# A change to a kernel

A Trainium2 kernel in raw Bass. Each change is traced through the code before it is run; then its result is given, and at the end why.

## The inputs

From the reference program:

~~~python
kernel_name = 'mk_flamingo_gated_d4_seqx_r8_41e615'
~~~

The reference program's inputs, by name, type and shape:

~~~text
x: float32 [4, 256, 256]
ctx_1024: float32 [4, 256, 128]
fside_BxSx2_0: float32 [4, 256, 2]
fside_BxS2xS2_0: float32 [4, 256, 256]
g_xattn: float32 [4]
g_ffn: float32 [4]
L0_xattn_in_proj_w: float32 [256, 128]
L0_xattn_conv_w: float32 [256, 4]
L0_xattn_conv_b: float32 [256]
L0_xattn_x_proj_w: float32 [40, 256]
L0_xattn_dt_proj_w: float32 [256, 8]
L0_xattn_dt_proj_b: float32 [256]
L0_xattn_A_log: float32 [256, 16]
L0_xattn_D: float32 [256]
L0_ffn_A: float32 [8, 64, 256]
L0_ffn_B: float32 [8, 256, 64]
L0_ffn_Wr: float32 [8, 256]
L0_ffn_br: float32 [8]
L1_xattn_Wq: float32 [256, 2048]
L1_xattn_Wk: float32 [128, 2048]
L1_xattn_Wv: float32 [128, 2048]
L1_xattn_Wo: float32 [2048, 256]
L1_xattn_gq: float32 [128]
L1_xattn_gk: float32 [128]
L1_ffn_w_gate: float32 [1024, 256]
L1_ffn_w_up: float32 [1024, 256]
L1_ffn_w_down: float32 [256, 1024]
L2_xattn_Wq: float32 [256, 256]
L2_xattn_Wkv: float32 [128, 512]
L2_xattn_Wout: float32 [256, 256]
L2_xattn_bout: float32 [256]
L2_ffn_gate_w: float32 [8, 256]
L2_ffn_w_up: float32 [8, 1024, 256]
L2_ffn_w_down: float32 [8, 256, 512]
L3_ffn_gate_w: float32 [256, 768]
L3_ffn_up_w: float32 [256, 768]
L3_ffn_down_w: float32 [768, 256]
L3_ffn_gate_scale: float32 [768]
L3_ffn_up_scale: float32 [768]
L3_ffn_down_scale: float32 [256]
~~~

## The kernel

This version passes the check below. Parts that the changes do not touch are left out, as marked.

~~~python
from contextlib import ExitStack
import numpy as np
import concourse.bass as bass
from concourse import mybir
ALU = mybir.AluOpType
ACT = mybir.ActivationFunctionType
AX = mybir.AxisListType
F32 = mybir.dt.float32
BF16 = mybir.dt.bfloat16
F16 = mybir.dt.float16
P = 128
NB, SEQ, DM = 4, 256, 256
NT = NB * SEQ // P
NTOK = NB * SEQ
DC = DM // P
CTX = 128
HALF = 512
LN_EPS = 1e-5
ROUND = 1.5 * 2.0 ** 23
# ... lines 20 to 29 left out
class Core:
    def __init__(self, nc, ctx, dram):
        self.nc, self.dram = nc, dram
        sb = lambda name, shape, dt=F32: ctx.enter_context(nc.sbuf_tensor(name, shape, dt))
        self.X = sb("X", [P, NT, DM])
# ... lines 35 to 37 left out
        self.meanvar = sb("meanvar", [P, NT, 2])
        self.rstd = sb("rstd", [P, NT])
        self.ident = sb("ident", [P, P])
        self.identh = sb("identh", [P, P], BF16)
        self.ones = sb("ones", [P, P])
        self.eps = sb("eps", [P, 1])
        self.gates = sb("gates", [P, 8])
        self.bank = ctx.enter_context(nc.psum_tensor("bank", [P, 8, HALF], F32))
        self.past = []
# ... lines 47 to 52 stand in the diff
        self.low_bias, self.low_rank8 = sb("low_bias", [P, 8]), sb("low_rank8", [P, 8])
        self.low_select = sb("low_select", [8, HALF], BF16)
        self.low_in = self.nc.alloc_semaphore(name="low_in")
    def hold_ternary(self, ctx):
        sb = lambda name, shape, dt=F32: ctx.enter_context(self.nc.sbuf_tensor(name, shape, dt))
# ... lines 58 to 60 left out
        sb = lambda name, shape, dt=F32: ctx.enter_context(self.nc.sbuf_tensor(name, shape, dt))
# ... lines 62 to 71 left out
        sb = lambda name, shape, dt=F32: ctx.enter_context(self.nc.sbuf_tensor(name, shape, dt))
        self.wup, self.wdn = sb("wup", [P, 8, DC * 2 * HALF]), sb("wdn", [P, 8, HALF // P * DM])
    def hold_rounded(self, ctx):
        sb = lambda name, shape, dt=F32: ctx.enter_context(self.nc.sbuf_tensor(name, shape, dt))
# ... lines 76 to 83 left out
class Stage:
    def __init__(self, core, name):
        self.core, self.nc, self.name = core, core.nc, name
        self.semaphores = []
    def __enter__(self):
        self.stack = ExitStack()
        self.stack.__enter__()
        self.stats_done = self.sem("stats_done")
        self.aggr_done = self.sem("aggr_done")
        self.root_done = self.sem("root_done")
        self.rstd_done = self.sem("rstd_done")
# ... lines 95 to 101 left out
    def sb(self, name, shape, dt=F32):
        return self.stack.enter_context(self.nc.sbuf_tensor(f"{self.name}_{name}", shape, dt))
    def sem(self, name):
        self.semaphores.append(self.nc.alloc_semaphore(name=f"{self.name}_{name}"))
        return self.semaphores[-1]
    def look_ahead(self):
        self.ahead_stats, self.ahead_aggr, self.ahead_root = (self.sem(n) for n in ("ahead_stats", "ahead_aggr", "ahead_root"))
    def ahead_stats_of(self, dve, tiles):
        c = self.core
        for t in tiles:
            dve.bn_stats(c.stats[:, t, :], c.X[:, t, :]).then_inc(self.ahead_stats, 1)
    def ahead_aggr_of(self, dve, tiles):
        c = self.core
# ... lines 115 to 123 stand in the diff
    def ahead_reciprocal(self, dve, h):
        cols = slice(h * NT // 2, (h + 1) * NT // 2)
        dve.wait_ge(self.ahead_root, h + 1)
        dve.reciprocal(self.core.rstd[:, cols], self.core.rstd[:, cols])
    def normalise_vector(self, dve):
        c = self.core
        for t in range(NT):
            dve.tensor_scalar(c.xn[:, t, :], c.X[:, t, :], c.meanvar[:, t, 0:1], c.rstd[:, t:t + 1],
                              ALU.subtract, ALU.mult).then_inc(self.xn_ready, 1)
    def norm_vector(self, dve, complete=None):
        c = self.core
        halves = [range(h * NT // 2, (h + 1) * NT // 2) for h in range(2)]
        for h, tiles in enumerate(halves):
            if complete is not None:
                complete(h)
            for t in tiles:
                dve.bn_stats(c.stats[:, t, :], c.X[:, t, :]).then_inc(self.stats_done, 1)
            for t in tiles:
                dve.wait_ge(self.stats_done, t + 1)
                dve.bn_aggr(c.meanvar[:, t, :], c.stats[:, t, :]).then_inc(self.aggr_done, 1)
        for h, tiles in enumerate(halves):
            cols = slice(tiles[0], tiles[-1] + 1)
            dve.wait_ge(self.root_done, h + 1)
            dve.reciprocal(c.rstd[:, cols], c.rstd[:, cols]).then_inc(self.rstd_done, 1)
            dve.wait_ge(self.rstd_done, h + 1)
            for t in tiles:
                dve.tensor_scalar(c.xn[:, t, :], c.X[:, t, :], c.meanvar[:, t, 0:1], c.rstd[:, t:t + 1],
                                  ALU.subtract, ALU.mult).then_inc(self.xn_ready, 1)
# ... lines 152 to 159 left out
    def norm_root_half(self, act, h):
        c = self.core
        cols = slice(h * NT // 2, (h + 1) * NT // 2)
        act.wait_ge(self.aggr_done, (h + 1) * NT // 2)
        act.activation(c.rstd[:, cols], c.meanvar[:, cols, 1], ACT.Sqrt, bias=c.eps[:, 0:1]).then_inc(self.root_done, 1)
    def norm_root(self, act):
        for h in range(2):
            self.norm_root_half(act, h)
    def norm_bring(self, act):
        c = self.core
        for h in range(2):
            act.wait_ge(self.turned, 4 * (h + 1))
            for k in range(DC):
                act.copy(c.xnT[:, k, h * HALF:(h + 1) * HALF], c.bank[:, 2 * k + h, :]).then_inc(self.xnT_ready, 1)
    def norm_scalar(self, act):
        self.norm_root(act)
        self.norm_bring(act)
# ... lines 177 to 185 left out
def stage_ssm(core):
    nc, d = core.nc, core.dram
    NS, TAPS, DR = 16, 4, 8
    CC = 2
# ... lines 190 to 196 left out
    with core.stage("ssm") as s:
        s.look_ahead()
        w_in, ctxT = s.sb("w_in", [P, CC * P]), s.sb("ctxT", [P, NTOK])
# ... lines 200 to 229 left out
        S = {n: s.sem(n) for n in names}
        b_in = [s.sem(f"b_in{r}") for r in range(NROW)]
        bank = core.bank
        gate = core.gates[:, 0:1]
        DT_BANK = (0, 6)
        two = lambda a: a.rearrange("p (h n) -> p h n", h=2)
# ... lines 236 to 245 left out
        with nc.Block() as block:
            @block.sync
            def _(sp):
                sp.dma_start(w_in[:, :], d["l0x_in"]).then_inc(S["in_s"], 16)
                sp.dma_start(ctxT[:, :], d["ctxT"]).then_inc(S["in_s"], 16)
# ... lines 251 to 261 left out
                sp.dma_start(core.low_select[:, :].rearrange("p (e r) -> p e r", e=8),
# ... lines 263 to 268 stand in the diff
                sp.wait_ge(S["rows_ready"], 1)
# ... lines 270 to 505 left out
            def _(dve):
                steps = [0]
                def chain(ins):
                    steps[0] += 1
                    ins.then_inc(S["step"], 1)
# ... lines 511 to 516 stand in the diff
                    raw = bank[:, 2 * k:2 * k + 2, :].rearrange("p h (b n) -> p (h b) n", b=2)
                    for back in range(1, TAPS):
                        j = TAPS - 1 - back
                        late = out[:, :, back:SEQ]
                        ins = dve.scalar_tensor_tensor(late, raw[:, :, 0:SEQ - back], conv_w[:, k, j:j + 1], late, ALU.mult, ALU.add)
                        if back < TAPS - 1:
                            chain(ins)
                    ins.then_inc(S["conv_done"], 1)
                dve.wait_ge(S["x_s"], 16)
                for t in range(NT):
                    dve.bn_stats(core.stats[:, t, :], core.X[:, t, :]).then_inc(s.stats_done, 1)
                for t in range(NT):
                    dve.wait_ge(s.stats_done, t + 1)
                    dve.bn_aggr(core.meanvar[:, t, :], core.stats[:, t, :]).then_inc(s.aggr_done, 1)
# ... lines 531 to 533 left out
                for t in range(BY_POOL):
                    dve.tensor_scalar(core.xn[:, t, :], core.X[:, t, :], core.meanvar[:, t, 0:1], core.rstd[:, t:t + 1],
                                      ALU.subtract, ALU.mult).then_inc(S["z_normal"], 1)
# ... lines 537 to 619 left out
def stage_lora_moe(core):
    nc, d = core.nc, core.dram
    NE, RANK = 8, 64
    ER = NE * RANK
    JC = ER // P
    with core.stage("lora") as s:
        wA, wB, wR, bias, rank8 = core.low_A, core.low_B, core.low_R, core.low_bias, core.low_rank8
# ... lines 627 to 637 left out
        TINY = 2.0 ** -60
        EXPONENT = 0x7F800000
# ... lines 640 to 643 left out
        core.vo_in = s.sem("vo_in")
        half_in = [s.sem(f"half_in{i}") for i in range(4)]
        weighed, sized, rooted, half_ready, sizes_clear, sizes_out = (s.sem(n) for n in (
            "weighed", "sized", "rooted", "half_ready", "sizes_clear", "sizes_out"))
# ... lines 648 to 653 stand in the diff
        bank = core.bank
        lgp = bank[:, 4, 0:2 * P].rearrange("p (h j r) -> p j h r", h=2, j=4)[:, :, :, 0:NE]
        gate = core.gates[:, 4:5]
        with nc.Block() as block:
            @block.sync
            def _(sp):
# ... lines 660 to 663 left out
                sp.dma_start(core.ctxT_in, d["ctxT"]).then_inc(half_in[1], 16)
# ... lines 665 to 671 left out
            def _(pe):
# ... lines 673 to 679 left out
                last.then_inc(l_summed, 1)
# ... lines 681 to 686 stand in the diff
                    last.then_inc(h_done, 1)
# ... lines 688 to 693 left out
                def out(t):
                    pe.wait_ge(masked, 4 * (t // 4) + 4)
                    if t >= 2:
                        pe.wait_ge(added, t - 1)
# ... lines 698 to 702 left out
                pe.wait_ge(l_brought, 1)
# ... lines 704 to 709 stand in the diff
                for t in range(NT):
# ... lines 711 to 724 left out
                pe.matmul(bank[:, 6, 0:3], core.ones[:, :], rowsum[:, :], start=True, stop=True).then_inc(sums_out, 1)
                for t in range(2, NT):
                    if t == 5:
                        pe.wait_ge(weighed, 7)
                        pe.matmul(bank[:, 5, 0:12], core.ones[:, :], sizes[:, :], start=True, stop=True).then_inc(sizes_out, 1)
                    out(t)
            @block.scalar
            def _(act):
                junk = core.wvo[:, :, :].rearrange("p h n -> p (h n)")
                wk_flat, ctxT_flat = core.wk_half[:, 0, :, :].rearrange("p h n -> p (h n)"), core.ctxT_half[:, 0, :]
                def weigh(src, kind, k):
                    cols = slice(k * NTOK, (k + 1) * NTOK)
                    act.wait_ge(sizes_clear, 1)
                    await_count(act, weighed, (0, 2, 3)[kind] + k)
                    act.activation(junk[:, cols], src[:, cols], ACT.Square, scale=2.0 ** -20,
                                   accum_out=sizes[:, 4 * kind + k:4 * kind + k + 1]).then_inc(weighed, 1)
                def high(halves, src, kind, k):
                    cols = slice(k * NTOK, (k + 1) * NTOK)
                    act.activation(halves[:, cols], src[:, cols], ACT.Copy, scale=core.half_scale[:, kind:kind + 1])
                s.norm_bring(act)
                act.wait_ge(l_summed, 1)
# ... lines 746 to 751 stand in the diff
# ... lines 752 to 768 left out
                act.activation(core.half_power[:, :], size[:, :], ACT.Sqrt, scale=2.0 ** 40).then_inc(rooted, 1)
# ... lines 770 to 779 left out
            def _(dve):
                links = [0]
                def chain(ins):
                    links[0] += 1
                    ins.then_inc(chained, 1)
                    dve.wait_ge(chained, links[0])
# ... lines 786 to 791 stand in the diff
                                        bias[:, :].unsqueeze(1).unsqueeze(1).to_broadcast([P, NT // 2, 2, NE]), ALU.add))
                chain(dve.tensor_reduce(m1[:, :], lg[:, :, :], AX.X, ALU.max))
                dve.tensor_tensor(lg[:, :, :], lg[:, :, :], wide(m1[:, :]), ALU.subtract).then_inc(shifted, 1)
                dve.wait_ge(exps, 1)
                dve.tensor_reduce(total[:, :], e8[:, :, :], AX.X, ALU.add)
                chain(dve.tensor_reduce(emax[:, :], e8[:, :, :], AX.X, ALU.max))
# ... lines 798 to 800 left out
# ... lines 801 to 806 stand in the diff
                    dve.scalar_tensor_tensor(core.X[:, t, :], bank[:, O_BANK[t % 2], 0:DM], weight[:, t:t + 1], core.X[:, t, :],
                                             ALU.mult, ALU.add).then_inc(added, 1)
                def half_scales():
                    power, scale = core.half_power[:, :], core.half_scale[:, :]
# ... lines 811 to 819 left out
                def bounded(i):
# ... lines 821 to 827 left out
                def row_sum(i):
                    dve.wait_ge(raw_in[i], 16)
                    dve.tensor_reduce(rowsum[:, i:i + 1], raw[i][:, :], AX.X, ALU.add, apply_absolute_value=True).then_inc(sums, 1)
# ... lines 831 to 861 left out
def stage_attention_16(core):
    nc, d = core.nc, core.dram
    NH, HD = 16, 128
    LN_SCALE = -0.5 * float(np.log(HD))
    P_SCALE = 2.0 ** 12
    TINY = 2.0 ** -100
    EXPONENT = 0x7F800000
    with core.stage("a16") as s:
        keys, wvo, wk, ctxT, c_half = core.keys, core.wvo, core.wk_half, core.ctxT_half, core.c_half
# ... lines 871 to 876 left out
        wq_in, wq = s.sb("wq_in", [P, 2, DC * HD]), s.sb("wq", [P, 2, 2, DC * HD], F16)
# ... lines 878 to 885 left out
        bias = s.sb("bias", [P, 2, 2])
# ... lines 887 to 891 left out
        in_s, consts = s.sem("in_s"), s.sem("consts")
        wq_loaded = [s.sem(f"wq_loaded{k}") for k in range(2)]
        names = ("backs", "wq_hi", "wq_split", "xn_hi", "xn_split", "c_hi", "c_split", "wk_split", "vo_topped", "vo_sum", "vo_step", "vo_scaled", "vo_hi_ready", "vo_split",
                 "gain_done", "k_done", "k_squared", "k_brought", "k_sums", "k_logs", "k_rows", "k_spread", "key_ready", "vo_done", "vo_ready",
# ... lines 896 to 901 stand in the diff
# ... lines 902 to 911 left out
        with nc.Block() as block:
            @block.sync
            def _(sp):
# ... lines 915 to 917 left out
                sp.dma_start(gains[:, :], d["l1x_gains"]).then_inc(in_s, 16)
# ... lines 919 to 1119 left out
            def _(act):
# ... lines 1121 to 1191 left out
                def exps(n, p, j):
# ... lines 1193 to 1197 left out
                    for q in range(2):
                        last = act.activation(prob[:, j, q, :], bank[:, 2 + j, q * SEQ:(q + 1) * SEQ], ACT.Exp,
                                              scale=q_factor[:, p, 2 * j + q:2 * j + q + 1],
                                              bias=bias[:, j, q:q + 1], accum_out=total[:, j, q:q + 1])
# ... lines 1202 to 1237 left out
                unit(2 * NH - 1, 1, True, False)
# ... lines 1239 to 1244 stand in the diff
                pool.memset(pick[:, :], 0.0).then_inc(consts, 1)
# ... lines 1246 to 1256 left out
                def key_square(n):
                    cols = slice(n % 2 * HALF, (n % 2 + 1) * HALF)
# ... lines 1259 to 1289 left out
            def _(dve):
# ... lines 1291 to 1293 left out
                def vo_tops_of(k):
                    dve.wait_ge(S["vo_ready"], 2 * k + 2)
                    dve.tensor_reduce(vo_tops[:, k:k + 1], quarter(wvo_flat, k), AX.X, ALU.max,
                                      apply_absolute_value=True).then_inc(S["vo_step"], 1)
# ... lines 1298 to 1309 left out
                def xn_low(i):
                    h, c = i // DC, i % DC
                    dve.wait_ge(S["xn_hi"], i + 1)
                    cols = slice(h * HALF, (h + 1) * HALF)
# ... lines 1314 to 1454 left out
                        unit(2 * i + p, p)
# ... lines 1456 to 1465 stand in the diff
    FC = FF // P
# ... lines 1467 to 1469 left out
    with core.stage("bit") as s:
# ... lines 1471 to 1487 left out
        consts, step = s.sem("consts"), s.sem("step")
# ... lines 1489 to 1492 left out
        negated = s.sem("negated")
# ... lines 1494 to 1499 stand in the diff
        XQ_BANK = (5, 7)
        with nc.Block() as block:
# ... lines 1502 to 1506 left out
            def _(pe):
# ... lines 1508 to 1577 left out
                for t in (NT - 2, NT - 1):
                    turn_fq(t)
# ... lines 1580 to 1586 stand in the diff
                    act.copy(xqT[:, :, t * P:(t + 1) * P], half_bf(XQ_BANK[t % 2])[:, 0:DC * P].rearrange("p (c n) -> p c n", c=DC)
# ... lines 1588 to 1618 left out
                for n in range(2 * NT):
# ... lines 1620 to 1627 left out
                    if n % 2 == 1 and n >= 5:
# ... lines 1629 to 1634 stand in the diff
                pool.wait_ge(consts, 2 * 16)
# ... lines 1636 to 1644 left out
            def _(dve):
                steps = [0]
                def chain(ins):
                    steps[0] += 1
# ... lines 1649 to 1665 stand in the diff
                    dve.wait_ge(s.xn_ready, tiles[-1] + 1)
                    chain(dve.tensor_reduce(amax[:, cols], core.xn[:, cols, :], AX.X, ALU.max, apply_absolute_value=True))
                    chain(dve.tensor_scalar(amax[:, cols], amax[:, cols], EPS, None, ALU.max))
                    chain(dve.reciprocal(qscale[:, cols], amax[:, cols]))
                    chain(dve.tensor_scalar(qscale[:, cols], qscale[:, cols], QMAX, None, ALU.mult))
                    for t in tiles[0::2]:
                        for u in (t, t + 1):
                            dve.tensor_scalar(shifted[:, u % 2, :], core.xn[:, u, :], qscale[:, u:u + 1], ROUND,
                                              ALU.mult, ALU.add).then_inc(xq_shifted, 1)
                        if t == tiles[0]:
                            chain(dve.reciprocal(back[:, cols], qscale[:, cols]))
                        for u in (t, t + 1):
                            dve.wait_ge(xq_shifted, u + 1)
                            dve.tensor_scalar(xq[:, u, :], shifted[:, u % 2, :], ROUND, QMAX - 1, ALU.subtract, ALU.min
                                              ).then_inc(xq_ready, 1)
# ... lines 1681 to 1688 stand in the diff
                    dve.wait_ge(h_done, 2 * t + 2)
                    f0, f1 = fly[:, 0, :], fly[:, 1, :]
                    pair = lambda a, m: a.rearrange("p (a two b) -> p a two b", two=2, b=m * P)
                    dve.wait_ge(h_copied, t + 1)
                    chain(dve.tensor_tensor(fly[:, 0, 0:HALF], fly2[:, :], bank[:, 4, :], ALU.add))
                    dve.tensor_tensor(fly[:, 0, HALF:FF], fly2[:, :], bank[:, 4, :], ALU.subtract).then_inc(h_read, 1)
# ... lines 1695 to 1705 left out
                    dve.tensor_scalar(fq[:, t % 2, :], f0, ROUND, QMAX - 1, ALU.subtract, ALU.min).then_inc(fq_ready, 1)
                    chain(dve.tensor_tensor(back2[:, col], amax2[:, col], out_scale[:, :], ALU.mult))
                def add(t):
# ... lines 1709 to 1721 stand in the diff
    SCALE = float(HD) ** -0.5
    FREQS = (1.0, 0.01)
    PI = 3.1415925
    TURN_HI, TURN_LO = 6.28125, 2 * float(np.pi) - 6.28125
    EXPONENT = 0x7F800000
    TINY = 1e-30
    TOP = 2.0 ** 11
    XN_TOP = float(DM) ** 0.5
# ... lines 1730 to 1737 left out
    NBLOCK = NSTEP // 2
# ... lines 1739 to 1745 stand in the diff
        later = core.wdn[:, EARLY:, :].rearrange("p e n -> p (e n)")
        q_stack = later[:, 0:NQ * NTOK // 2].bitcast(F16).rearrange("p (u n) -> p u n", u=NQ)
# ... lines 1748 to 1758 stand in the diff
        values = s.sb("values", [P, NT, NH, VW])
        tops, shift = s.sb("tops", [P, 3, 2, 2 * QUAD]), s.sb("shift", [2 * QUAD, NSH, SEQ], F16)
# ... lines 1761 to 1767 stand in the diff
                 "inv_done", "attn_ready", "attn_turned", "attnT_ready", "out_done", "bias_added", "added")
        S = {n: s.sem(n) for n in names}
        placed = [s.sem(f"placed{k}") for k in range(NSH)]
        bank = core.bank
# ... lines 1772 to 1779 left out
# ... lines 1780 to 1790 stand in the diff
# ... lines 1791 to 1799 left out
# ... lines 1800 to 1807 stand in the diff
                        pe.wait_ge(S["crossed_r"], t - 2)
                    for c in range(DC):
                        pe.matmul(bank[:, t % 3, 0:DM], core.xnT[:, c, t * P:(t + 1) * P], wq[:, c, :],
# ... lines 1811 to 1950 left out
                def turn_out(t):
# ... lines 1952 to 1954 left out
                    for c in range(DC):
                        last = pe.transpose(bank[:, t % 2, c * P:(c + 1) * P], attn[:, t, c * P:(c + 1) * P], core.ident[:, :])
                    last.then_inc(S["attn_turned"], 1)
                turn_out(0)
                for t in range(NT):
                    if t + 1 < NT:
                        turn_out(t + 1)
                    pe.wait_ge(S["attnT_ready"], t + 1)
                    if t >= 2:
                        pe.wait_ge(S["added"], t - 1)
                    for c in range(DC):
                        last = pe.matmul(bank[:, 2 + t % 2, 0:DM], attnT[:, t % 2, c, :], wout[:, c, :], start=c == 0, stop=c == DC - 1)
# ... lines 1967 to 1977 stand in the diff
                    act.wait_ge(S["values_done"], t + 1)
                    act.copy(values[:, t, :, 0:HD], bank[:, 3, 0:DM].rearrange("p (h d) -> p h d", d=HD)
                             ).then_inc(S["v_ready"], 1)
                def high(t):
# ... lines 1982 to 1984 left out
                    for k in range(2):
                        src = roped[:, t % 2, k * DM:(k + 1) * DM].rearrange("p (h d) -> p h d", d=HD)
                        dst = slots[:, t % 2, k, :, 0:3 * HD].rearrange("p h (r d) -> p h r d", d=HD)
                        dst = dst[:, :, 0:2, :] if k else dst[:, :, 0:3:2, :]
# ... lines 1989 to 2043 left out
            def _(pool):
# ... lines 2045 to 2048 left out
                pool.memset(values[:, :, :, HD:VW], 1.0).then_inc(S["values_one"], 1)
# ... lines 2050 to 2057 left out
                for t in range(NT):
# ... lines 2059 to 2063 left out
                                       ).then_inc(S["roped_ready"], 1)
# ... lines 2065 to 2071 stand in the diff
                pool.tensor_tensor(core.X[:, :, :], core.X[:, :, :], bout[:, :].unsqueeze(1).to_broadcast([P, NT, DM]), ALU.add
# ... lines 2073 to 2122 stand in the diff
                def rotate(t):
# ... lines 2124 to 2195 left out
def stage_moe(core):
    nc, d = core.nc, core.dram
    NE, FF = 8, 512
# ... lines 2199 to 2202 left out
    PAIRS, TAGS = 2 * NT, 5
# ... lines 2204 to 2213 left out
        before, ones_h = s.sb("before", [P, P], BF16), s.sb("ones_h", [P, P], BF16)
        tiles, ends, bases = (s.sb(n, [P, NE]) for n in ("tiles", "ends", "bases"))
# ... lines 2216 to 2240 left out
        turn_in = s.sem("turn_in")
# ... lines 2242 to 2248 left out
        core.x_back = [s.sem(f"x_back{h}") for h in range(2)]
# ... lines 2250 to 2252 left out
        bank = core.bank
# ... lines 2254 to 2480 left out
                def chain(ins):
                    links[0] += 1
                    ins.then_inc(chained, 1)
                    dve.wait_ge(chained, links[0])
# ... lines 2485 to 2616 left out
        w_scale = [s.sb(f"w_scale{r}", [P, NT]) for r in range(2)]
        w_scale_row = [s.sb(f"w_scale_row{r}", [P, NTOK]) for r in range(2)]
        xq = [s.sb(f"xq{r}", [P, NT, wide(r)], BF16) for r in range(2)]
        wq = [s.sb(f"wq{r}", [P, NT, wide(r)], BF16) for r in range(2)]
# ... lines 2621 to 2624 left out
        w_in, c_in, step, shift_ready = s.sem("w_in"), s.sem("c_in"), s.sem("step"), s.sem("shift_ready")
# ... lines 2626 to 2631 left out
        silu_done, a_ready, a_turned, times, added = (s.sem(n) for n in (
            "silu_done", "a_ready", "a_turned", "times", "added"))
        bank = core.bank
        gate = core.gates[:, 3:4]
        shape = lambda a: a.rearrange("p (b i) n -> p b i n", b=NB)
        tiles = lambda h: slice(NT // 2 * h, NT // 2 * (h + 1))
# ... lines 2638 to 2753 left out
                def chain(ins):
                    steps[0] += 1
                    ins.then_inc(step, 1)
                    dve.wait_ge(step, steps[0])
# ... lines 2758 to 2839 left out
def stage_fp8_ffn(core):
# ... lines 2841 to 2843 left out
    with core.stage("fp8") as s:
# ... lines 2845 to 2852 left out
        gate_up, silu_done, fused, out_done, times, added = (s.sem(n) for n in (
            "gate_up", "silu_done", "fused", "out_done", "times", "added"))
        bank = core.bank
# ... lines 2856 to 2860 left out
        with nc.Block() as block:
# ... lines 2862 to 2922 left out
            def _(dve):
# ... lines 2924 to 2930 left out
                def low_part(n):
                    dve.wait_ge(f_mid, n + 1)
                    dve.tensor_tensor(part_of(2, n), f_rest[:, n % 2, :], part_of(1, n), ALU.subtract).then_inc(f_lo, 1)
# ... lines 2934 to 2944 left out
                for t in range(NT):
                    dve.wait_ge(out_done, t // 2 + 1)
                    if t >= 2:
                        dve.wait_ge(added, t - 1)
# ... lines 2949 to 2951 left out
                    dve.scalar_tensor_tensor(core.X[:, t, :], scaled[:, t % 2, :], gate, core.X[:, t, :],
                                             ALU.mult, ALU.add).then_inc(added, 1)
# ... lines 2954 to 2959 stand in the diff
            with ExitStack() as held:
                core.hold_ternary(held)
                with ExitStack() as keys:
# ... lines 2963 to 3048 left out
~~~

## The check

Each version is built for the chip and then run in the instruction-level simulator with its race detector on. The run must end, and the outputs must be finite and agree with the reference within bounds. A version can fail by a data race, a semaphore race, a deadlock, NaN or inf, wrong values, a read of memory that it has not written, or a refusal by the build. The simulator fills memory that was never written with NaN and refuses most reads of bytes that still belong to an earlier tile. The race detector takes semaphore waits and drains, with what follows from them, as order. Queue order serves between TensorE's matmuls and transposes, except in the row-tile case below; on another engine it does not order a compute instruction's write after an earlier compute instruction's read, whatever the distance. It also counts as data races, when nothing orders them, two engines on one PSUM bank and 32-partition quadrant, reads included; two matmuls from different row tiles of one tiling mode into one bank and quadrant; and two Pool instructions in which different Q7 cores both read or both write the same 16 partitions, the cores being counted from each operand's start partition. A wait on an engine's compute instruction covers its earlier compute instructions. Most reads of SBUF or PSUM bytes last written under another tensor's name are refused, padding included.

## Change 1, to the kernel above

~~~diff
--- before.py
+++ after.py
@@ -47,6 +47,13 @@
         self.xn_rows, self.x_rows = (nc.dram_tensor(n, [NTOK + P, DM], F32).ap() for n in ("moe_xn_rows", "moe_x_rows"))
         self.dump_zero = nc.alloc_semaphore(name="dump_zero")
         self.blank = sb("blank", [P, DM])
+    def hold_angles(self, ctx):
+        sb = lambda name, shape, dt=F32: ctx.enter_context(self.nc.sbuf_tensor(name, shape, dt))
+        self.turn_q, self.turn_kv, self.turn_pos = sb("turn_q", [P, DC, DM]), sb("turn_kv", [P, 2 * DM]), sb("turn_pos", [P, NT, 2])
+        self.tall = sb("tall", [P, 4])
+        self.cos8, self.sin8 = sb("cos8", [P, NT, 2, 8]), sb("sin8", [P, NT, 2, 8])
+        self.exp_scale = sb("exp_scale", [P, 1])
+        self.turn_in = self.nc.alloc_semaphore(name="turn_in")
     def hold_low_rank(self, ctx):
         sb = lambda name, shape, dt=F32: ctx.enter_context(self.nc.sbuf_tensor(name, shape, dt))
         self.low_A, self.low_B, self.low_R = sb("low_A", [P, DC, HALF]), sb("low_B", [P, HALF // P, DM]), sb("low_R", [P, DC, 32])
@@ -115,9 +122,9 @@
         for t in tiles:
             dve.wait_ge(self.ahead_stats, t + 1)
             dve.bn_aggr(c.meanvar[:, t, :], c.stats[:, t, :]).then_inc(self.ahead_aggr, 1)
-    def ahead_roots(self, act):
+    def ahead_roots(self, act, halves=range(2)):
         c = self.core
-        for h in range(2):
+        for h in halves:
             cols = slice(h * NT // 2, (h + 1) * NT // 2)
             act.wait_ge(self.ahead_aggr, (h + 1) * NT // 2)
             act.activation(c.rstd[:, cols], c.meanvar[:, cols, 1], ACT.Sqrt, bias=c.eps[:, 0:1]).then_inc(self.ahead_root, 1)
@@ -263,6 +270,9 @@
                              d["select3"][0:8, 0:8 * P].rearrange("p (e r) -> p e r", e=8)[:, :, 0:64]).then_inc(core.low_in, 16)
                 sp.dma_start(core.low_A[:, :, :], d["l0_A"].rearrange("(c p) e -> p c e", p=P)).then_inc(core.low_in, 16)
                 sp.dma_start(core.low_B[:, :, :], d["l0_B"].rearrange("(c p) e -> p c e", p=P)).then_inc(core.low_in, 16)
+                sp.dma_start(core.turn_kv[:, :], d["l2x_kv"]).then_inc(core.turn_in, 16)
+                sp.dma_start(core.turn_q[:, :, :], d["l2x_q"].rearrange("(c p) n -> p c n", p=P)).then_inc(core.turn_in, 16)
+                sp.dma_start(core.turn_pos[:, :, :], d["pos"].rearrange("(t p) k -> p t k", p=P)).then_inc(core.turn_in, 16)
                 sp.wait_ge(S["blank_set"], 1)
                 for rows in (core.xn_rows, core.x_rows):
                     sp.dma_start(rows[NTOK:NTOK + P, :], core.blank[:, :]).then_inc(core.dump_zero, 16)
@@ -511,6 +521,8 @@
                     dve.wait_ge(S["step"], steps[0])
                 dve.memset(core.ones[:, :], 1.0).then_inc(S["set_up"], 1)
                 dve.memset(core.eps[:, :], LN_EPS).then_inc(S["set_up"], 1)
+                dve.wait_ge(S["in_s"], 2 * 16)
+                dve.tensor_reduce(core.tall[:, 3:4], ctxT[:, :], AX.X, ALU.max, apply_absolute_value=True)
                 for k in range(CC):
                     dve.wait_ge(S["tapped"], k + 1)
                     out = conv[:, k, :].rearrange("p (b n) -> p b n", b=NB)
@@ -648,6 +660,16 @@
         h_done, masked, hot_ready, hot_turned, chosen_ready, spread_done, mask_ready, weight_ready, out_done, added = (
             s.sem(n) for n in ("h_done", "masked", "hot_ready", "hot_turned", "chosen_ready", "spread_done", "mask_ready",
                                "weight_ready", "out_done", "added"))
+        FREQS = (1.0, 0.01)
+        PI = 3.1415925
+        TURN_HI, TURN_LO = 6.28125, 2 * float(np.pi) - 6.28125
+        LOW, TOP = 1e-30, 2.0 ** 11
+        XN_TOP = float(DM) ** 0.5
+        bound, power, w_scale = s.sb("bound", [P, 2]), s.sb("power", [P, 2]), s.sb("w_scale", [P, 2])
+        angle, turns, trig = (s.sb(n, [P, NT, 2, 4]) for n in ("angle", "turns", "trig"))
+        tall, pos, cos8, sin8 = core.tall, core.turn_pos, core.cos8, core.sin8
+        tall_ready, bound_done, bound_read, angles_ready, trig_done = (s.sem(n) for n in (
+            "tall_ready", "bound_done", "bound_read", "angles_ready", "trig_done"))
         GROUPS = [(j, h) for h in range(2) for j in range(JC)]
         H_BANK = (0, 1, 2, 3, 5, 6, 0, 1)
         M_BANK, O_BANK = (4, 7), (2, 3)
@@ -681,6 +703,8 @@
                 def hidden(g):
                     j, h = GROUPS[g]
                     await_count(pe, masked, g - 5)
+                    if g == 5:
+                        pe.wait_ge(bound_read, 1)
                     for c in range(DC):
                         last = pe.matmul(bank[:, H_BANK[g], :], wA[:, c, j * P:(j + 1) * P], core.xnT[:, c, h * HALF:(h + 1) * HALF],
                                          start=c == 0, stop=c == DC - 1)
@@ -704,6 +728,8 @@
                 for h in range(2):
                     last = pe.transpose(bank[:, 4, h * P:(h + 1) * P], l_rows[:, h * P:(h + 1) * P], core.ident[:, :])
                 last.then_inc(logits, 1)
+                pe.wait_ge(tall_ready, 1)
+                pe.matmul(bank[:, 6, 0:2], core.ones[:, :], bound[:, :], start=True, stop=True).then_inc(bound_done, 1)
                 hidden(1)
                 hidden(2)
                 pe.wait_ge(hot_ready, 1)
@@ -746,6 +772,9 @@
                 act.copy(l_rows[:, :], bank[:, 7, 0:SEQ]).then_inc(l_brought, 1)
                 act.wait_ge(shifted, 1)
                 act.activation(e8[:, :, :], lg[:, :, :], ACT.Exp).then_inc(exps, 1)
+                act.preload_act_table_set("trig_and_small")
+                act.wait_ge(angles_ready, 1)
+                act.activation(trig[:, :, :, :], angle[:, :, :, :], ACT.Sin).then_inc(trig_done, 1)
                 act.wait_ge(hot_turned, 1)
                 for h in range(2):
                     act.copy(chosen[:, h * HALF:(h + 1) * HALF], bank[0:NE, M_BANK[h], :]).then_inc(chosen_ready, 1)
@@ -786,6 +815,23 @@
                 s.normalise_vector(dve)
                 wide = lambda a: a.unsqueeze(2).to_broadcast([P, NT, NE])
                 mid = lambda a: a.unsqueeze(1).to_broadcast([P, NT, NE])
+                dve.wait_ge(core.turn_in, 3 * 16)
+                dve.tensor_reduce(tall[:, 0:2], core.turn_q[:, :, :], AX.X, ALU.max, apply_absolute_value=True)
+                chain(dve.tensor_reduce(tall[:, 2:3], core.turn_kv[:, 0:DM], AX.X, ALU.max, apply_absolute_value=True))
+                chain(dve.tensor_tensor(bound[:, 0:1], tall[:, 0:1], tall[:, 1:2], ALU.add))
+                dve.tensor_tensor(bound[:, 1:2], tall[:, 2:3], tall[:, 3:4], ALU.mult)
+                dve.tensor_scalar(bound[:, 0:1], bound[:, 0:1], XN_TOP, None, ALU.mult).then_inc(tall_ready, 1)
+                sines = angle[:, :, 0, :].rearrange("p t (k f) -> p t k f", f=2)
+                for f in range(2):
+                    ins = dve.tensor_scalar(sines[:, :, :, f], pos[:, :, :], FREQS[f], None, ALU.mult)
+                chain(ins)
+                chain(dve.tensor_scalar(angle[:, :, 1, :], angle[:, :, 0, :], float(np.pi) / 2, None, ALU.add))
+                chain(dve.tensor_scalar(turns[:, :, :, :], angle[:, :, :, :], 0.5 / float(np.pi), ROUND, ALU.mult, ALU.add))
+                chain(dve.tensor_scalar(turns[:, :, :, :], turns[:, :, :, :], ROUND, None, ALU.subtract))
+                for c in (TURN_HI, TURN_LO):
+                    chain(dve.scalar_tensor_tensor(angle[:, :, :, :], turns[:, :, :, :], -c, angle[:, :, :, :],
+                                                   ALU.mult, ALU.add))
+                dve.tensor_scalar(angle[:, :, :, :], angle[:, :, :, :], PI, -PI, ALU.min, ALU.max).then_inc(angles_ready, 1)
                 dve.wait_ge(core.low_in, 6 * 16)
                 dve.wait_ge(logits, 1)
                 chain(dve.tensor_tensor(lg[:, :, :].rearrange("p (j h) e -> p j h e", h=2), lgp,
@@ -801,6 +847,22 @@
                 chain(dve.reciprocal(total[:, :], total[:, :]))
                 chain(dve.scalar_tensor_tensor(coef[:, :], total[:, :], 1.0 / RANK, emax[:, :], ALU.mult, ALU.mult))
                 dve.tensor_scalar(weight[:, :], coef[:, :], gate, None, ALU.mult).then_inc(weight_ready, 1)
+                dve.wait_ge(bound_done, 1)
+                dve.tensor_scalar(power[:, :], bank[:, 6, 0:2], LOW, None, ALU.max).then_inc(bound_read, 1)
+                dve.wait_ge(bound_read, 1)
+                bits = power[:, :].bitcast(mybir.dt.uint32)
+                chain(dve.tensor_scalar(bits, bits, EXPONENT, None, ALU.bitwise_and))
+                chain(dve.reciprocal(w_scale[:, :], power[:, :]))
+                dve.tensor_scalar(power[:, :], power[:, :], 1.0 / TOP, None, ALU.mult)
+                chain(dve.tensor_scalar(w_scale[:, :], w_scale[:, :], TOP, None, ALU.mult))
+                dve.wait_ge(trig_done, 1)
+                by_kind = lambda a, kind: a[:, :, kind, :].rearrange("p t (k two) -> p t k two", two=2)
+                for kind in range(2):
+                    by = w_scale[:, kind:kind + 1]
+                    for e in range(2):
+                        dve.tensor_scalar(by_kind(cos8, kind)[:, :, :, e], trig[:, :, 1, :], by, None, ALU.mult)
+                        dve.tensor_scalar(by_kind(sin8, kind)[:, :, :, e], trig[:, :, 0, :], by, (-1.0, 1.0)[e], ALU.mult, ALU.mult)
+                dve.scalar_tensor_tensor(core.exp_scale[:, :], power[:, 0:1], float(8) ** -0.5, power[:, 1:2], ALU.mult, ALU.mult)
                 def add(t):
                     dve.wait_ge(out_done, t + 1)
                     dve.wait_ge(weight_ready, 1)
@@ -896,6 +958,7 @@
                  "added", "q_done", "q_squared", "q_ready", "q_sums", "q_logs", "q_rows", "q_turned", "q_factors", "s_done", "top", "bias_ready",
                  "exp_done", "inv_ready", "p_ready", "p_turned", "hi_ready", "pT_ready", "mix_done", "mix_hi_ready", "mix_ready", "out_done", "rounded", "tern_done")
         S = {n: s.sem(n) for n in names}
+        s.look_ahead()
         bank = core.bank
         gate = core.gates[:, 1:2]
         RING, PAIRS = 3, NH // 2
@@ -1239,6 +1302,8 @@
                 mix_high(2 * NH - 1, 0)
                 high_part(2 * NH - 1, 1)
                 mix_high(2 * NH - 1, 1)
+                act.preload_act_table_set("sqrt_and_others")
+                s.ahead_roots(act, range(1))
             @block.gpsimd
             def _(pool):
                 pool.memset(ln_scale[:, :], LN_SCALE).then_inc(consts, 1)
@@ -1456,10 +1521,14 @@
                 unit(2 * NH - 2, 0, later=False)
                 unit(2 * NH - 1, 1, later=False)
                 mix_low(2 * NH - 1, 0)
+                dve.wait_ge(S["added"], 2)
+                s.ahead_stats_of(dve, range(NT // 2))
                 bring(2 * NH - 1, 1)
+                s.ahead_aggr_of(dve, range(NT // 2))
                 mix_low(2 * NH - 1, 1)
                 for j in range(2):
                     add(1, j)
+                s.ahead_reciprocal(dve, 0)
 def stage_bitnet(core):
     nc, d = core.nc, core.dram
     FF = 1024
@@ -1494,6 +1563,7 @@
         up_done, h_copied = s.sem("up_done"), s.sem("h_copied")
         h_done, h_read, fq_ready, fq_turned, fqT_ready, out_done, added = (s.sem(n) for n in (
             "h_done", "h_read", "fq_ready", "fq_turned", "fqT_ready", "out_done", "added"))
+        s.look_ahead()
         bank = core.bank
         gate = core.gates[:, 5:6]
         half_bf = lambda b: bank[:, b, :].bitcast(BF16)
@@ -1580,7 +1650,9 @@
                     down(t)
             @block.scalar
             def _(act):
-                s.norm_root(act)
+                act.wait_ge(s.aggr_done, NT // 2)
+                act.activation(core.rstd[:, NT // 2:NT], core.meanvar[:, NT // 2:NT, 1], ACT.Sqrt, bias=core.eps[:, 0:1]
+                               ).then_inc(s.root_done, 1)
                 act.preload_act_table_set("silu_and_others")
                 def bring_xq(t):
                     act.wait_ge(xq_turned, t + 1)
@@ -1629,6 +1701,8 @@
                         bring_fq(n // 2 - 2)
                 bring_fq(NT - 2)
                 bring_fq(NT - 1)
+                act.preload_act_table_set("sqrt_and_others")
+                s.ahead_roots(act)
             @block.gpsimd
             def _(pool):
                 core.clear_past()
@@ -1649,17 +1723,18 @@
                     ins.then_inc(step, 1)
                     dve.wait_ge(step, steps[0])
                 halves = [range(h * NT // 2, (h + 1) * NT // 2) for h in range(2)]
-                for tiles in halves:
-                    for t in tiles:
+                def second_statistics():
+                    for t in halves[1]:
                         dve.bn_stats(core.stats[:, t, :], core.X[:, t, :]).then_inc(s.stats_done, 1)
-                    for t in tiles:
-                        dve.wait_ge(s.stats_done, t + 1)
+                    for i, t in enumerate(halves[1]):
+                        dve.wait_ge(s.stats_done, i + 1)
                         dve.bn_aggr(core.meanvar[:, t, :], core.stats[:, t, :]).then_inc(s.aggr_done, 1)
                 def quantize(h, tiles):
                     cols = slice(tiles[0], tiles[-1] + 1)
-                    dve.wait_ge(s.root_done, h + 1)
-                    dve.reciprocal(core.rstd[:, cols], core.rstd[:, cols]).then_inc(s.rstd_done, 1)
-                    dve.wait_ge(s.rstd_done, h + 1)
+                    if h == 1:
+                        dve.wait_ge(s.root_done, 1)
+                        dve.reciprocal(core.rstd[:, cols], core.rstd[:, cols]).then_inc(s.rstd_done, 1)
+                        dve.wait_ge(s.rstd_done, 1)
                     for t in tiles:
                         dve.tensor_scalar(core.xn[:, t, :], core.X[:, t, :], core.meanvar[:, t, 0:1], core.rstd[:, t:t + 1],
                                           ALU.subtract, ALU.mult).then_inc(s.xn_ready, 1)
@@ -1681,8 +1756,9 @@
                         if t == tiles[0]:
                             chain(dve.tensor_scalar(gback[:, cols], back[:, cols], wback[:, 0:1], None, ALU.mult))
                             dve.tensor_scalar(uback[:, cols], back[:, cols], wback[:, 1:2], None, ALU.mult).then_inc(xq_scaled, 1)
-                for h, tiles in enumerate(halves):
-                    quantize(h, tiles)
+                quantize(0, halves[0])
+                second_statistics()
+                quantize(1, halves[1])
                 dve.wait_ge(xq_scaled, 2)
                 chain(dve.tensor_scalar(out_scale[:, :], wback[:, 2:3], gate, 1.0 / 32, ALU.mult, ALU.mult))
                 def butterflies(t):
@@ -1709,13 +1785,23 @@
                     dve.wait_ge(out_done, t + 1)
                     dve.scalar_tensor_tensor(core.X[:, t, :], bank[:, 6, 0:DM], back2[:, t:t + 1], core.X[:, t, :],
                                              ALU.mult, ALU.add).then_inc(added, 1)
+                def statistics(t):
+                    dve.wait_ge(added, t + 1)
+                    s.ahead_stats_of(dve, range(t, t + 1))
                 for t in range(NT):
                     if t >= 3:
                         add(t - 3)
                     await_count(dve, fq_ready, t)
                     butterflies(t)
+                    if t >= 3:
+                        statistics(t - 3)
+                s.ahead_aggr_of(dve, range(NT // 2))
                 for t in range(NT - 3, NT):
                     add(t)
+                    statistics(t)
+                s.ahead_aggr_of(dve, range(NT // 2, NT))
+                for h in range(2):
+                    s.ahead_reciprocal(dve, h)
 def stage_attention_32(core):
     nc, d = core.nc, core.dram
     NH, HD = 32, 8
@@ -1739,7 +1825,7 @@
     NSH = 4
     with core.stage("a32") as s:
         s.look_ahead()
-        wq, wkv, wout = s.sb("wq", [P, DC, DM]), s.sb("wkv", [P, 2 * DM]), s.sb("wout", [P, DC, DM])
+        wq, wkv, wout = core.turn_q, core.turn_kv, s.sb("wout", [P, DC, DM])
         later = core.wup[:, EARLY:, :].rearrange("p e n -> p (e n)")
         prob = later[:, 0:6 * 4 * SEQ].rearrange("p (f k n) -> p f k n", f=6, k=4)
         k_stack = later[:, 6 * 4 * SEQ:].bitcast(F16).rearrange("p (u n) -> p u n", u=NQ)
@@ -1748,11 +1834,7 @@
         ctxT = later[:, NQ * NTOK // 2:]
         bout = s.sb("bout", [P, DM])
         ident16 = s.sb("ident16", [P, P], F16)
-        tall = s.sb("tall", [P, 4])
-        bound, power, w_scale, exp_scale = s.sb("bound", [P, 2]), s.sb("power", [P, 2]), s.sb("w_scale", [P, 2]), s.sb("exp_scale", [P, 1])
-        pos = s.sb("pos", [P, NT, 2])
-        angle, turns, trig = (s.sb(n, [P, NT, 2, 4]) for n in ("angle", "turns", "trig"))
-        cos8, sin8 = s.sb("cos8", [P, NT, 2, HD]), s.sb("sin8", [P, NT, 2, HD])
+        cos8, sin8, exp_scale = core.cos8, core.sin8, core.exp_scale
         straight, crossed = s.sb("straight", [P, 2, 2 * DM]), s.sb("crossed", [P, 2, 2 * DM])
         roped = s.sb("roped", [P, 2, 2 * DM])
         slots = s.sb("slots", [P, 2, 2, NH, ROWS], F16)
@@ -1761,7 +1843,7 @@
         outT = s.sb("outT", [P, 2, SEQ])
         inverse, attn = s.sb("inverse", [P, 2, 2, QUAD]), s.sb("attn", [P, NT, DM])
         attnT = s.sb("attnT", [P, 2, DC, P])
-        names = ("w_in", "pos_in", "step", "angles_ready", "trig_done", "tall_ready", "bounded", "ident16_ready",
+        names = ("w_in", "ctx_in", "ident16_ready",
                  "slots_clear", "values_one", "banks_clear", "qk_done", "values_done", "crossed_r", "roped_ready",
                  "hi_ready", "lo_ready", "v_ready", "turned32", "q_stacked", "k_stacked", "found", "top_done", "experts_in",
                  "top_turned", "shift_ready", "st_done", "exp_done", "av_done", "outT_ready", "quad_turned",
@@ -1780,11 +1862,8 @@
         with nc.Block() as block:
             @block.sync
             def _(sp):
-                sp.dma_start(wkv[:, :], d["l2x_kv"]).then_inc(S["w_in"], 16)
-                sp.dma_start(ctxT[:, :], d["ctxT"]).then_inc(S["w_in"], 16)
-                sp.dma_start(pos[:, :, :], d["pos"].rearrange("(t p) k -> p t k", p=P)).then_inc(S["pos_in"], 16)
-                for dst, n in ((wq, "l2x_q"), (wout, "l2x_out")):
-                    sp.dma_start(dst[:, :, :], d[n].rearrange("(c p) n -> p c n", p=P)).then_inc(S["w_in"], 16)
+                sp.dma_start(ctxT[:, :], d["ctxT"]).then_inc(S["ctx_in"], 16)
+                sp.dma_start(wout[:, :, :], d["l2x_out"].rearrange("(c p) n -> p c n", p=P)).then_inc(S["w_in"], 16)
                 sp.dma_start(bout[:, :], d["l2x_bout"].partition_broadcast(P)).then_inc(S["w_in"], 16)
                 for n in range(NBLOCK):
                     b, u = n // (NQ // 2), 2 * (n % (NQ // 2))
@@ -1800,8 +1879,7 @@
             @block.tensor
             def _(pe):
                 s.norm_tensor(pe)
-                pe.wait_ge(S["tall_ready"], 1)
-                pe.matmul(bank[:, 7, 0:2], core.ones[:, :], bound[:, :], start=True, stop=True).then_inc(S["bounded"], 1)
+                pe.wait_ge(S["ctx_in"], 16)
                 pe.wait_ge(s.xnT_ready, 4)
                 def project(t):
                     if t >= 3:
@@ -1967,11 +2045,8 @@
                     last.then_inc(S["out_done"], 1)
             @block.scalar
             def _(act):
-                s.norm_scalar(act)
                 act.copy(ident16[:, :], core.ident[:, :]).then_inc(S["ident16_ready"], 1)
-                act.preload_act_table_set("trig_and_small")
-                act.wait_ge(S["angles_ready"], 1)
-                act.activation(trig[:, :, :, :], angle[:, :, :, :], ACT.Sin).then_inc(S["trig_done"], 1)
+                s.norm_bring(act)
                 act.wait_ge(S["slots_clear"], 2)
                 act.wait_ge(S["values_one"], 1)
                 def bring_values(t):
@@ -2065,7 +2140,7 @@
                     if t >= 1:
                         low(t - 1)
                 low(NT - 1)
-                pool.wait_ge(S["w_in"], 5 * 16)
+                pool.wait_ge(S["w_in"], 2 * 16)
                 pool.wait_ge(s.xn_ready, NT)
                 pool.tensor_scalar(bout[:, :], bout[:, :], gate, None, ALU.mult).then_inc(S["bias_added"], 1)
                 pool.wait_ge(S["bias_added"], 1)
@@ -2073,50 +2148,8 @@
                                    ).then_inc(S["bias_added"], 1)
             @block.vector
             def _(dve):
-                steps = [0]
-                def chain(ins):
-                    steps[0] += 1
-                    ins.then_inc(S["step"], 1)
-                    dve.wait_ge(S["step"], steps[0])
                 dve.memset(bank[:, 6:8, 0:SEQ], 0.0).then_inc(S["banks_clear"], 1)
-                s.norm_vector(dve)
-                dve.wait_ge(S["w_in"], 5 * 16)
-                dve.tensor_reduce(tall[:, 0:2], wq[:, :, :], AX.X, ALU.max, apply_absolute_value=True)
-                dve.tensor_reduce(tall[:, 2:3], wkv[:, 0:DM], AX.X, ALU.max, apply_absolute_value=True)
-                chain(dve.tensor_reduce(tall[:, 3:4], ctxT[:, :], AX.X, ALU.max, apply_absolute_value=True))
-                chain(dve.tensor_tensor(bound[:, 0:1], tall[:, 0:1], tall[:, 1:2], ALU.add))
-                dve.tensor_scalar(bound[:, 0:1], bound[:, 0:1], XN_TOP, None, ALU.mult)
-                dve.tensor_tensor(bound[:, 1:2], tall[:, 2:3], tall[:, 3:4], ALU.mult).then_inc(S["tall_ready"], 1)
-                dve.wait_ge(S["pos_in"], 16)
-                sines = angle[:, :, 0, :].rearrange("p t (k f) -> p t k f", f=2)
-                for f in range(2):
-                    ins = dve.tensor_scalar(sines[:, :, :, f], pos[:, :, :], FREQS[f], None, ALU.mult)
-                chain(ins)
-                chain(dve.tensor_scalar(angle[:, :, 1, :], angle[:, :, 0, :], float(np.pi) / 2, None, ALU.add))
-                chain(dve.tensor_scalar(turns[:, :, :, :], angle[:, :, :, :], 0.5 / float(np.pi), ROUND, ALU.mult, ALU.add))
-                chain(dve.tensor_scalar(turns[:, :, :, :], turns[:, :, :, :], ROUND, None, ALU.subtract))
-                for c in (TURN_HI, TURN_LO):
-                    chain(dve.scalar_tensor_tensor(angle[:, :, :, :], turns[:, :, :, :], -c, angle[:, :, :, :],
-                                                   ALU.mult, ALU.add))
-                dve.tensor_scalar(angle[:, :, :, :], angle[:, :, :, :], PI, -PI, ALU.min, ALU.max).then_inc(S["angles_ready"], 1)
-                dve.wait_ge(S["bounded"], 1)
-                chain(dve.tensor_scalar(power[:, :], bank[:, 7, 0:2], TINY, None, ALU.max))
-                bits = power[:, :].bitcast(mybir.dt.uint32)
-                chain(dve.tensor_scalar(bits, bits, EXPONENT, None, ALU.bitwise_and))
-                chain(dve.reciprocal(w_scale[:, :], power[:, :]))
-                dve.tensor_scalar(w_scale[:, :], w_scale[:, :], TOP, None, ALU.mult).then_inc(S["step"], 1)
-                dve.tensor_scalar(power[:, :], power[:, :], 1.0 / TOP, None, ALU.mult).then_inc(S["step"], 1)
-                steps[0] += 2
-                dve.wait_ge(S["step"], steps[0])
-                dve.wait_ge(S["trig_done"], 1)
-                pairs = lambda a, kind: a[:, :, kind, :].rearrange("p t (k two) -> p t k two", two=2)
-                for kind in range(2):
-                    by = w_scale[:, kind:kind + 1]
-                    for e in range(2):
-                        dve.tensor_scalar(pairs(cos8, kind)[:, :, :, e], trig[:, :, 1, :], by, None, ALU.mult)
-                        ins = dve.tensor_scalar(pairs(sin8, kind)[:, :, :, e], trig[:, :, 0, :], by, (-1.0, 1.0)[e], ALU.mult, ALU.mult)
-                chain(ins)
-                dve.scalar_tensor_tensor(exp_scale[:, :], power[:, 0:1], SCALE, power[:, 1:2], ALU.mult, ALU.mult)
+                s.normalise_vector(dve)
                 heads = lambda a: a.rearrange("p (k h n) -> p k h n", k=2, n=HD)
                 wide = lambda a: a.unsqueeze(2).to_broadcast([P, 2, NH, a.shape[-1]])
                 at = lambda a, e: a.rearrange("p (k h n two) -> p k h n two", k=2, two=2, n=HD // 2)[:, :, :, :, e]
@@ -2954,6 +2987,8 @@
 def build(nc, dram):
     with ExitStack() as ctx:
         core = Core(nc, ctx, dram)
+        angles = ctx.enter_context(ExitStack())
+        core.hold_angles(angles)
         with ExitStack() as low:
             core.hold_low_rank(low)
             stage_ssm(core)
~~~

### Trace

1. Hunks in order.
 - `hold_angles` adds `turn_q`, `turn_kv`, `turn_pos`, `tall`, `cos8`, `sin8`, `exp_scale` and semaphore `turn_in`.
 - `ahead_roots` takes `halves`.
 - ssm: three DMAs on `turn_in`, and a DVE reduce of `ctxT` into `tall[:, 3:4]`.
 - lora: `bound`, `power`, `w_scale`, `angle`, `turns`, `trig`; five semaphores; a matmul into bank 6; a wait before hidden group 5; Sin on ACT; the angle and scale arithmetic on DVE.
 - a16: look-ahead statistics, root and reciprocal for half 0.
 - bit: half 0 uses them; new look-ahead for both halves.
 - a32: `wq`, `wkv`, `cos8`, `sin8`, `exp_scale` come from core; `w_in` falls from five DMAs to two; `ctx_in` is new; the norm statistics, the bound matmul, the angle block and `chain` go.
 - build: enters `hold_angles`.

2. Space. Per partition: 2048 + 2048 + 64 + 16 + 512 + 512 + 4 = 5204 bytes, held from the start on. The totals of the stages cannot be formed, because their allocations are left out.

3. ssm. Does the reduce read landed bytes? `w_in` and `ctxT` give `in_s` 16 each, and the wait is for 32. Whether a left-out DMA also uses `in_s` is not printed. `tall[:, 3:4]` is next read in lora, in a later block. `core.turn_in` receives 3 × 16, and lora waits for `3 * 16`, the full sum, as the Trainium skill's page "DMA: Bandwidth & Descriptors" requires.

4. lora bound. The chained reduce of `tall[:, 2:3]` covers the earlier reduce of `tall[:, 0:2]`. The sum into `bound[:, 0:1]` is chained. The product goes to column 1, then column 0 is scaled with `tall_ready`; a wait on that instruction covers the product too. PE then writes bank 6. Does it meet a hidden group there? `H_BANK` gives groups 0 to 4 banks 0, 1, 2, 3, 5; group 5 is the first in bank 6. `if g == 5: pe.wait_ge(bound_read, 1)` orders its matmul behind DVE's read.

5. lora cycle? DVE gives `tall_ready` and `angles_ready` before it waits for `logits`. PE gives `logits` before it waits for `tall_ready`. ACT gives `exps` before it waits for `angles_ready`. DVE waits for `bound_done`, issued by PE before `hidden(1)`, so PE has not yet reached group 5's wait. After `exps`, `trig_done` needs only `angles_ready`. No cycle shows.

6. lora arithmetic. Both sine columns are written before `chain(ins)`; every dependent step is chained. `power` is read from bank 6 under `bound_read`, masked, and inverted with a chain before `power` is scaled. The chain on the final `w_scale` also covers the scaled `power`. The shapes [P, NT, 4] match on both sides of the cos8 and sin8 writes. ACT's set change before Sin does not disturb later functions, since the Trainium skill's page "ScalarE: Activation LUTs" says that a back-end pass puts the needed load before each activation.

7. a16 look-ahead. `ahead_stats` rises 1 to 4 and `ahead_aggr_of` waits for 1 to 4. ACT's root waits for `ahead_aggr` 4, after its last `mix_high`; DVE issues the aggregates before its last `mix_low`, so neither holds the other. The reciprocal waits for `ahead_root` 1. `S["added"]` 2 should mean that half 0 is complete; the body and calls of `add(0, j)` are left out, though `add(1, j)` for two j suggests two increments a half.

8. bit start. `quantize(0)` skips the root and takes the finished `rstd[:, 0:4]`. `second_statistics` covers tiles 4 to 7 with waits 1 to 4; ACT waits for `aggr_done` 4 and gives one `root_done`; DVE waits for 1, then `rstd_done` 1. `quantize(0)` has no printed wait on ACT, so ACT's early wait does not close a loop.

9. bit end. For t = 3, `add(0)`, then butterflies, then `statistics(0)` waits for `added` 1. At t = 7, `statistics(4)` makes `ahead_stats` 5. The aggregates 0 to 3 follow, then tiles 5, 6, 7 raise it to 8, then aggregates 4 to 7. Do these writes of `stats` meet the old reads? Tiles 4 to 7 were read by aggregates that precede `aggr_done`, then `root_done`, which DVE waited for. Writes of `meanvar` follow the waited `xn_ready`. Roots wait for 4 and 8, reciprocals for 1 and 2. Closed.

10. a32 start. `normalise_vector` reads statistics finished in bit. PE waits `ctx_in` 16 before it projects, which covers the new `ctxT` load; `wq` and `wkv` landed before lora finished. The memset of banks 6 and 7 precedes DVE's `xn_ready`, so PE's later use follows it. `norm_bring` needs no root.

11. a32 `wout`. It remains a stage tensor, written by `sp.dma_start(wout[:, :, :], ...).then_inc(S["w_in"], 16)`. What used to order PE's read? DVE had `dve.wait_ge(S["w_in"], 5 * 16)`, then `tall_ready`, and PE had `pe.wait_ge(S["tall_ready"], 1)`. All three are removed. PE's replacement, `pe.wait_ge(S["ctx_in"], 16)`, concerns `ctxT` only. The skill's DMA page says that two DMAs are not ordered by queue, so `ctx_in` proves nothing of `wout`.

12. Is there another path to `pe.matmul(bank[:, 2 + t % 2, 0:DM], attnT[:, t % 2, c, :], wout[:, c, :]...)`? The printed waiter on `w_in` is Pool, `pool.wait_ge(S["w_in"], 2 * 16)`, after `low(NT - 1)`. After it Pool gives only `bias_added`. An untouched PE wait for the old total of 80 could never be met by the new 32, and no PE wait on `w_in` is in the diff. PE at t = 0 waits for `attnT_ready` 1, with no `added` wait; at t = 1 likewise. At t = 2 it waits for `added` 1, which may follow `bias_added`. So the first two output tiles read `wout` on the strength of the attention chain. DVE's wait on `bias_added` is in left-out lines; its natural need is the update of X, which comes after `out_done`, thus after those matmuls. DVE's wait would supply the order only if placed earlier than the attention result.

13. Weighing. Lora, a16 and bit close on their printed waits, apart from the left-out `add(0, j)` and `in_s` counts. The fault met is in a32: the printed lines leave the DMA write of `wout` unordered with PE's reads for tiles 0 and 1. The DMA lands long before in time, so values would stay right; the race detector is what would stop it. Space and a hidden early `bias_added` wait remain uncertain. The forecast is a data race on `wout`.

Verdict before the run: it fails with a data race (chance of passing: 42 in 100).

### Result

The version failed with a data race.

~~~text
RaceCondition: Single-core race (core 0)
READ(a32_wout) without proper synchronization with prior op WRITE(a32_wout) that updates a32_w_in to 16, but this READ only waited on a32_w_in >= 0 since its last clear or decrement (3 increments before that are not counted). The prior op is SDMA packets on HWDGE queue of SP (qSPDynamicHW) engines 0,1,2,3,4,5,6,7,8,9,10,11,12,13,14,15 (#80 on engine 0).
Prior Instruction I-5624 :  SP DMACopy out=[dt.float32@a32_wout_set:[[512, 128], [256, 2], [1, 256]]] in=[dt.float32@in_l2x_out_dram_set:[[256, 128], [32768, 2], [1, 256]]] queue=qSPDynamicHW mode=Copy oob_is_err=True cce_op=AluOpType.bypass single_packet=False ant_dge_precooked=True  update:S[a32_w_in]+=16
Current Instruction I-7135 :  PE Matmult wait:S[a32_attnT_ready]>=1 out=[dt.float32@bank_set+1024:[[4096, 128], [1, 256]]] in=[dt.float32@a32_wout_set:[[512, 128], [1, 256]], dt.float32@a32_attnT_set:[[512, 128], [1, 128]]] start_tensor_calc=True stop_tensor_calc=False tile_size=(128, 128) tile_position=(0, 0) 
~~~

## Trying a fix

Steps 11 and 12 found it: the write is SP's `a32_wout` DMA, raising `a32_w_in` to 16; PE's I-7135 waits only for `a32_attnT_ready` 1. PE needs its own wait for 32, since `bout` shares the semaphore; one before the output loop covers both tiles.

~~~diff
--- before.py
+++ after.py
@@ -2035,4 +2035,5 @@
                     last.then_inc(S["attn_turned"], 1)
                 turn_out(0)
+                pe.wait_ge(S["w_in"], 2 * 16)
                 for t in range(NT):
                     if t + 1 < NT:
~~~

Both DMAs on `w_in`, `wout` and `bout`, are issued by SP with no printed wait before them, so 32 is reached without PE and no loop closes. Every read of `wout` in the output loop then follows its write. No space or other count changes. The run had already reached the output projection of a32, which speaks for the order in the earlier stages; what remains is a fault in a later part, or a wrong value. Chance of passing: 86 in 100.

The patched version passed the check.

The run confirms that the wait for 32 orders PE's reads of `wout` and that no second fault in the check lay behind it; the patched version was not run on a chip. The patch cures the fault. It also makes PE wait for `bout`, which these matmuls do not read. Beside `pe.wait_ge(S["ctx_in"], 16)` the wait would order the same reads.

## Why change 1 failed

The deciding rule comes from the Trainium skill's pages: engines synchronise only through semaphores, and DMA data has landed only at the full increment. Before the change, DVE's wait for all five loads, passed on to PE by `tall_ready`, protected the output matmuls. The chip therefore has a real hazard too. The load likely lands long before the read, so a wrong value might seldom appear (not run).

The trace in hindsight. Steps 11 and 12 decided it, and both hold; the message confirms tile 0. Recounted: 5204 bytes, group 5 in bank 6, `w_in` 2 × 16. Step 7 rested on the left-out `add(0, j)`, step 3 on left-out users of `in_s`, and step 12 on DVE's left-out `bias_added` wait. The message settles the last: no such path orders this read. The patched version passes with the other moves in place, which settles space, `added` and `in_s` for the checker. Step 13's "values would stay right" is a guess about time; no run shows it.

To carry over. When a computation moves to another stage and its waits go with it, list every DMA those waits covered, including loads used only later through another engine's semaphore, and find a full-count wait that still reaches each reader.
